# A change to a kernel

A Trainium2 kernel in raw Bass. Each change is traced through the code before it is run; then its result is given, and at the end why.

## The inputs

From the reference program:

~~~python
kernel_name = 'mk_gnn_resnorm_d2_gnn_r8_6564ee'
_drawn_inputs = setup_inputs
def setup_inputs(seed: int=0):
    np.random.seed(seed)
    _w = jnp.asarray
    def _rec_inputs():
        import jax
        import jax.numpy as jnp
        _gk = jax.random.key(seed)
        x = -0.000202 + 1 * jax.random.normal(jax.random.fold_in(_gk, 1), (12500, 256), jnp.float32)
        src = jax.random.randint(jax.random.fold_in(_gk, 2), (200000,), 0, 12500, jnp.int32)
        dst = jax.random.randint(jax.random.fold_in(_gk, 3), (200000,), 0, 12500, jnp.int32)
        _o = jnp.argsort(dst, stable=True)
        src = src[_o]
        dst = dst[_o]
        return (x, src, dst)
    x, src, dst = _rec_inputs()
    def _L0_gnn_setup():
        import jax, jax.numpy as jnp
        import numpy as np
        N_NODES = 3125
        N_EDGES = 50000
        D = 256
        key = jax.random.key(seed)
        k1, k2, k3, k4, k5 = jax.random.split(key, 5)
        feat = jax.random.normal(k1, (N_NODES, D), dtype=jnp.float32)
        src = jax.random.randint(k2, (N_EDGES,), 0, N_NODES, dtype=jnp.int32)
        dst = jax.random.randint(k3, (N_EDGES,), 0, N_NODES, dtype=jnp.int32)
        a = float(np.sqrt(6.0 / (D + D)))
        W1 = jax.random.uniform(k4, (D, D), minval=-a, maxval=a, dtype=jnp.float32)
        W2 = jax.random.uniform(k5, (D, D), minval=-a, maxval=a, dtype=jnp.float32)
        b = jnp.zeros((D,), dtype=jnp.float32)
        return {'feat': feat, 'W1': W1, 'W2': W2, 'b': b, 'src': src, 'dst': dst}
    _L0_gnn_all = _L0_gnn_setup()
    _L0_gnn_in = {k: v for k, v in _L0_gnn_all.items() if k in ('W1', 'W2', 'b')}
    del _L0_gnn_all
    def _L1_gnn_setup():
        import jax, jax.numpy as jnp
        import numpy as np
        N_NODES = 12500
        N_EDGES = 200000
        IN_DIM = 256
        OUT_DIM = 256
        key = jax.random.key(seed)
        k1, k2, k3 = jax.random.split(key, 3)
        x = jax.random.normal(k1, (N_NODES, IN_DIM), dtype=jnp.float32)
        limit = 0.1 * np.sqrt(6.0 / (IN_DIM + OUT_DIM))
        W = jax.random.uniform(k2, (OUT_DIM, IN_DIM), dtype=jnp.float32, minval=-limit, maxval=limit)
        b = jnp.zeros((OUT_DIM,), dtype=jnp.float32)
        edge_index = jax.random.randint(k3, (2, N_EDGES), 0, N_NODES, dtype=jnp.int64)
        return {'x': x, 'W': W, 'b': b, 'edge_index': edge_index}
    _L1_gnn_all = _L1_gnn_setup()
    _L1_gnn_in = {k: v for k, v in _L1_gnn_all.items() if k in ('W', 'b')}
    del _L1_gnn_all
    return {'x': x, 'src': src, 'dst': dst, 'L0_gnn_W1': _L0_gnn_in['W1'], 'L0_gnn_W2': _L0_gnn_in['W2'], 'L0_gnn_b': _L0_gnn_in['b'], 'L1_gnn_W': _L1_gnn_in['W'], 'L1_gnn_b': _L1_gnn_in['b']}
def setup_inputs(seed=0):
    import zlib
    import numpy as np
    out = dict(_drawn_inputs(seed))
    spreads = {'L0_gnn_b': (0.0, 0.8), 'L1_gnn_b': (0.0, 0.1)}
    factors = {'L0_gnn_W2': 3.893}
    for name, (base, spread) in spreads.items():
        noise = np.random.default_rng([zlib.crc32(name.encode()), seed]).standard_normal(out[name].shape)
        drawn = base * np.exp(spread * noise) if base else spread * noise
        out[name] = jnp.asarray(drawn.astype(out[name].dtype))
    for name, factor in factors.items():
        out[name] = (out[name] * factor).astype(out[name].dtype)
    return out
~~~

## The kernel

This version passes the check below. Parts that the changes do not touch are left out, as marked.

~~~python
import concourse.bass as bass
from concourse import mybir
from contextlib import ExitStack
F32, BF16, I32 = mybir.dt.float32, mybir.dt.bfloat16, mybir.dt.int32
ALU = mybir.AluOpType
ACT = mybir.ActivationFunctionType
AX = mybir.AxisListType
P = 128
D = 256
KF = D // P
NODES = 12500
EDGES = 200000
NW = -(-NODES // P)
NPAD = NW * P
LAST_ROWS = NODES - (NW - 1) * P
ROUNDS = NW // 2
U = 32
TILES = ROUNDS * U
GT = 8
GR = U // GT
GROUPS = TILES // GT
DW = D + 1
PITCH = 264
ACC_W = NW + 1
BLOCKS = -(-TILES // P)
FULL_TILES = EDGES // P
LAST_EDGES = EDGES - FULL_TILES * P
LAST_BLOCK_TILES = TILES - (BLOCKS - 1) * P
PAD_SRC = NPAD - 1
PAD_DST = NODES
HB = 16
PAIR = 2
SB = 4
STEP_BATCHES = 72
STEP_TILES = STEP_BATCHES * SB
SRC_BATCHES = (TILES - STEP_TILES) // HB
SPANS = 8
HI = NW
GPB = P // GT
LAST_K = 1
TURN_U = 20
MIX_U = 24
SPREAD_U = 2
LOOK_U = 14
AHEAD = 3
HOTS = 4
SUMS = 4
QT = U // 4
FINAL = -(-EDGES // P) - (ROUNDS - 1) * U
X_CHUNKS = [(w, min(w + 14, NW)) for w in range(-8, NW, 14)]
X_CHUNKS[0] = (0, X_CHUNKS[0][1])
RAW = U
DUMP = NPAD
SPILL_U = U - 4
SPILL_TILES = 3
SPILL_ROUNDS = ROUNDS - 2
SPILLS = [(i, SPILL_U + n) for i in range(1, 1 + SPILL_ROUNDS) for n in range(SPILL_TILES)]
STAGE = 16
RAW_FIRST = U - STAGE
SPILLS_FIRST = 76
SPILLS_A_CHUNK = 4
EARLY_ROUNDS = 2
EARLY = EARLY_ROUNDS * SPILL_TILES
STAGE_SLOT = [RAW_FIRST + (n - EARLY) % STAGE for n in range(STAGE)]
SPILLS_IN = [sum(STAGE_SLOT[n % STAGE] == u for n in range(len(SPILLS))) for u in range(U)]
def gnn(nc, x, src, dst, w1, w2, b0, wl, b1, out):
    table = [nc.dram_tensor("scaled_x", (NPAD, D), F32, kind="Internal").ap(),
             nc.dram_tensor("x1", (NPAD, D), F32, kind="Internal").ap()]
    spill = nc.dram_tensor("early_rows", (len(SPILLS) * P, D), F32, kind="Internal").ap()
    base_dram = nc.dram_tensor("group_bases", (BLOCKS * GPB,), I32, kind="Internal").ap()
    sums_dram = [nc.dram_tensor(f"sums{n}", (NPAD + P, DW), F32, kind="Internal").ap() for n in range(2)]
    with ExitStack() as ctx:
        def sb(name, shape, dt=F32):
            return ctx.enter_context(nc.sbuf_tensor(name, shape, dt))
        def sem(name):
            return ctx.enter_context(nc.semaphore(name))
        big = sb("big", [P, ACC_W * DW])
        acc = big[:, :].rearrange("p (w f) -> p w f", w=ACC_W)
        x_all = big[:, 0:NW * D].rearrange("p (w f) -> p w f", w=NW)
        ring = sb("ring", [P, U, PITCH])
        ring_flat = ring[:, :, :].rearrange("p u f -> p (u f)")
        nat = [ring_flat[:, n * BLOCKS * P:(n + 1) * BLOCKS * P] for n in range(2)]
        nat_i = [ring_flat[:, (2 + n) * BLOCKS * P:(3 + n) * BLOCKS * P].bitcast(I32) for n in range(2)]
        src_col = sb("src_col", [P, TILES + U], I32)
        dst_col = sb("dst_col", [P, TILES])
        dst_rel = sb("dst_rel", [P, TILES + AHEAD * GT])
        src_lo = sb("src_lo", [P, TILES], BF16)
        src_hi = sb("src_hi", [P, TILES + 2 * U], BF16)
# ... lines 89 to 92 left out
        dst_hot = hot_space
        digit_t = hot_space[:, :, :, :].rearrange("p b t n -> p (b t n)")[:, 0:TILES].bitcast(I32)
        lo_hot = [hot[:, n, :, 0:P, :] for n in range(2)]
        hi_hot = [hot[:, n, :, P:P + HI, :] for n in range(2)]
        steps = dst_rel[:, :].bitcast(BF16)[:, 0:3 * SB * (P + HI)].rearrange("p (n t j) -> p n t j", n=3, t=SB)
        halves = sb("halves", [P, 2, 2, D])
        step_digits = halves[:, :, :, :].rearrange("p s h f -> p (s h f)")[:, 0:2 * STEP_TILES].rearrange(
            "p (d t) -> p d t", d=2)
        idx = sb("idx", [P, U], I32)
        ident = sb("ident", [P, P])
        lower = sb("lower", [P, P])
        between = sb("between", [P, P])
        ones = sb("ones", [P, P])
        zeros = sb("zeros", [P, DW])
        dump_row = sb("dump_row", [P, 1])
        lane = sb("lane", [P, 1])
        epsilon = sb("epsilon", [P, 1])
        bounds = sb("bounds", [P, 2, BLOCKS])
        gmin = sb("gmin", [BLOCKS, GPB])
        gmax = sb("gmax", [BLOCKS, GPB])
        floor_i = sb("floor_i", [BLOCKS, GPB], I32)
        floor_late = sb("floor_late", [BLOCKS, GPB // GR, GR - LAST_K - 1], I32)
        floor_f = sb("floor_f", [BLOCKS, GPB])
        gmin_i = sb("gmin_i", [BLOCKS, GPB], I32)
        bad = sb("bad", [BLOCKS, 4])
        flag = sb("flag", [1, 1], I32)
        base_row = sb("base_row", [1, BLOCKS * GPB], I32)
        block_row = sb("block_row", [1, BLOCKS * GPB], I32)
        base_row_f = sb("base_row_f", [1, BLOCKS * GPB])
        here_mask = sb("here_mask", [P, 2, GROUPS])
        r = sb("r", [P, NW])
        r_edge = sb("r_edge", [P, RAW])
        early_src = r_edge[:, 0:EARLY].bitcast(I32)
        r_spill = sb("r_spill", [P, SPILL_TILES])
        root = sb("root", [P, NW])
        columns = sb("columns", [P, P])
        w1_s = sb("w1_s", [P, KF, D])
        w2_s = sb("w2_s", [P, KF, D])
        wt_s = sb("wt_s", [P, KF, D])
        b0_s = sb("b0_s", [P, D])
        b1_s = sb("b1_s", [P, D])
        x_t = [sb(f"x_t{n}", [P, D]) for n in range(2)]
        a_t = [sb(f"a_t{n}", [P, 2, KF, P]) for n in range(2)]
        out_t = [sb(f"out_t{n}", [P, D]) for n in range(2)]
        sums_t = sb("sums_t", [P, 2, DW])
        kept = sums_t[:, :, :].rearrange("p s f -> p (s f)").bitcast(BF16)
        spill_lo = kept[0:SPILL_ROUNDS, 0:SPILL_TILES * P]
        lo_turned = dst_col[:, 0:SPILL_TILES * P // 2].bitcast(BF16)
        ident_b = kept[:, SPILL_TILES * P:(SPILL_TILES + 1) * P]
        r_parts = kept[:, (SPILL_TILES + 1) * P:(SPILL_TILES + 1) * P + 3 * HI].rearrange("p (n h) -> p n h", n=3)
        spill_idx = [out_t[0][0:SPILL_ROUNDS, :].bitcast(I32), x_t[1][0:SPILL_ROUNDS, 0:P].bitcast(I32)]
        raw_idx = out_t[1][0:U, 0:P].bitcast(I32)
        raw_lo = out_t[1][0:U, P:P + P // 2].bitcast(BF16)
        found = a_t[0][:, :, :, :].rearrange("p h k n -> p (h k n)")[:, 0:4 * HI].rearrange("p (t h) -> p t h", t=4)
        r_rest = a_t[0][:, :, :, :].rearrange("p h k n -> p (h k n)")[:, 0:HI]
        raw_lo_turned = [a_t[1][:, n, :, :].rearrange("p k n -> p (k n)").bitcast(BF16) for n in range(2)]
        wl_s = [a_t[n][:, 0, :, :] for n in range(2)]
        e = [sb(f"e{n}", [P, D]) for n in range(2)]
        spill_found = dst_col[:, 2 * P:2 * P + SPILL_TILES * HI].rearrange("p (t h) -> p t h", t=SPILL_TILES)
        step_rows = [e[n][:, 0:HI] for n in range(2)]
# ... lines 153 to 156 left out
        banks = ctx.enter_context(nc.psum_tensor("banks", [P, 8, 512], F32))
        def group_sum(buf):
            return banks[:, buf, 0:DW]
# ... lines 160 to 177 left out
        bad_summed = sem("bad_summed")
        bases_made = sem("bases_made")
        bases_stored = sem("bases_stored")
        bases_loaded = sem("bases_loaded")
        bases_float = sem("bases_float")
        bases_spread = sem("bases_spread")
# ... lines 184 to 204 left out
        r_taken = sem("r_taken")
        ring_ones = sem("ring_ones")
        x_scaled_act = sem("x_scaled_act")
        x_scaled = sem("x_scaled")
        table_stored = [sem(f"table_stored{c}") for c in range(len(X_CHUNKS))]
        acc_zeroed_act = sem("acc_zeroed_act")
        acc_zeroed = sem("acc_zeroed")
# ... lines 212 to 216 left out
        groups_added = sem("groups_added")
        act_turn = sem("act_turn")
        x_in = [sem(f"x_in{n}") for n in range(2)]
        sums_in = sem("sums_in")
# ... lines 221 to 244 left out
        def group_no(layer, i, k):
            return layer * GROUPS + i * GR + k
        def node_no(layer, m):
            return layer * ROUNDS + m
        def load_x_rows(eng, layer, w, s):
            if layer == 1:
                eng.dma_start(x_t[s][:, :], table[1][bass.ds(w * P, P), :]).then_inc(x_in[s], 16)
            elif isinstance(w, int) and w == NW - 1:
                eng.dma_start(x_t[s][0:LAST_ROWS, :], x[w * P:NODES, :]).then_inc(x_in[s], 16)
            else:
                eng.dma_start(x_t[s][:, :], x[bass.ds(w * P, P), :]).then_inc(x_in[s], 16)
        @block.sync
        def _(sp):
            for n in range(EARLY_ROUNDS):
                first = ((1 + n) * U + SPILL_U) * P
                sp.dma_start(early_src[:, n * SPILL_TILES:(n + 1) * SPILL_TILES],
                             src[first:first + SPILL_TILES * P].rearrange("(u e) -> e u", e=P),
                             allow_slow_non_contiguous=True).then_inc(early_src_loaded, 16)
            for s in range(2):
                sp.sem_inc(stored[s], 16)
            sp.wait_ge(edges_padded, 1)
            for n, edges in enumerate((src, dst)):
                whole = (BLOCKS - 1) * P
                v = nat_i[n].rearrange("p (b e) -> p b e", b=BLOCKS)
                sp.dma_start(v[:, 0:BLOCKS - 1, :],
                             edges[0:whole * P].rearrange("(b p e) -> p b e", p=P, e=P)).then_inc(edges_loaded[n], 16)
                sp.dma_start(v[0:FULL_TILES - whole, BLOCKS - 1, :],
                             edges[whole * P:FULL_TILES * P].rearrange("(p e) -> p e", e=P)).then_inc(edges_loaded[n], 16)
                sp.dma_start(v[FULL_TILES - whole:FULL_TILES - whole + 1, BLOCKS - 1, 0:LAST_EDGES],
                             edges[FULL_TILES * P:EDGES].rearrange("(p e) -> p e", p=1)).then_inc(edges_loaded[n], 16)
            kept_idx = src[U * P:(1 + SPILL_ROUNDS) * U * P].rearrange("(i u e) -> i u e", u=U, e=P)
            sp.dma_start(spill_idx[0], kept_idx[:, SPILL_U:SPILL_U + 2, :]).then_inc(early_idx_loaded, 16)
            sp.dma_start(spill_idx[1], kept_idx[:, SPILL_U + 2, :]).then_inc(early_idx_loaded, 16)
            sp.dma_start(raw_idx, src[0:U * P].rearrange("(u e) -> u e", e=P)).then_inc(early_idx_loaded, 16)
            sp.wait_ge(x_padded, 1)
            x_rows = x[0:(NW - 1) * P, :].rearrange("(w p) f -> p w f", p=P)
            sp.dma_start(x_all[:, 0:NW - 1, :], x_rows).then_inc(x_loaded, 16)
            sp.dma_start(x_all[0:LAST_ROWS, NW - 1, :], x[(NW - 1) * P:NODES, :]).then_inc(x_loaded, 16)
            sp.dma_start(w1_s[:, :, :], w1.rearrange("(k p) n -> p k n", p=P)).then_inc(weights_loaded, 16)
            sp.dma_start(w2_s[:, :, :], w2.rearrange("(k p) n -> p k n", p=P)).then_inc(weights_loaded, 16)
            sp.dma_start(wl_s[0].rearrange("p a b -> p (a b)"), wl[0:P, :]).then_inc(weights_loaded, 16)
            sp.dma_start(wl_s[1].rearrange("p a b -> p (a b)"), wl[P:D, :]).then_inc(weights_loaded, 16)
            sp.dma_start(b0_s[:, :], b0.rearrange("(a n) -> a n", a=1).to_broadcast([P, D])).then_inc(weights_loaded, 16)
            sp.dma_start(b1_s[:, :], b1.rearrange("(a n) -> a n", a=1).to_broadcast([P, D])).then_inc(weights_loaded, 16)
            def store_spill(n):
                sp.wait_ge(rows_in[STAGE_SLOT[n % STAGE]], 16 * (n // STAGE + 1))
                sp.dma_start(spill[n * P:(n + 1) * P, :],
                             ring[:, STAGE_SLOT[n % STAGE], 0:D]).then_inc(spilled[n % STAGE], 16)
            for n in range(SPILLS_FIRST):
                store_spill(n)
            sp.wait_ge(bases_made, 1)
            sp.dma_start(base_dram.rearrange("(b j) -> b j", b=BLOCKS), gmin_i[:, :]).then_inc(bases_stored, 16)
            sp.wait_ge(bases_stored, 16)
            sp.dma_start(base_row[:, :], base_dram.rearrange("(a n) -> a n", a=1)).then_inc(bases_loaded, 16)
            for c, (first, end) in enumerate(X_CHUNKS):
                sp.wait_ge(x_scaled, c + 1)
                sp.dma_start(table[0][first * P:end * P, :].rearrange("(w p) f -> p w f", p=P),
                             x_all[:, first:end, :]).then_inc(table_stored[c], 16)
                for n in range(SPILLS_FIRST + c * SPILLS_A_CHUNK, SPILLS_FIRST + (c + 1) * SPILLS_A_CHUNK):
                    store_spill(n)
            for n in range(SPILLS_FIRST + len(X_CHUNKS) * SPILLS_A_CHUNK, len(SPILLS)):
                store_spill(n)
            sp.wait_ge(lookup_made, 1)
            def load_x(layer, m, w, s):
                load_x_rows(sp, layer, w, s)
            def store(layer, m, w, s):
                sp.wait_ge(out_ready[s], node_no(layer, m) + 1)
                if layer == 0:
                    sp.dma_start(table[1][bass.ds(w * P, P), :], out_t[s][:, :]).then_inc(stored[s], 16)
                elif isinstance(w, int) and w == NW - 1:
                    sp.dma_start(out[w * P:NODES, :], out_t[s][0:LAST_ROWS, :]).then_inc(stored[s], 16)
                else:
                    sp.dma_start(out[bass.ds(w * P, P), :], out_t[s][:, :]).then_inc(stored[s], 16)
            def next_pair(layer, m, loads=False):
                if loads:
                    sp.wait_ge(var_ready, node_no(layer, m) + 1)
                    for s in range(2):
                        load_x(layer, m + 1, 2 * m + 2 + s, s)
                for s in range(2):
                    store(layer, m, 2 * m + s, s)
            def layer_end(layer):
                for s in range(2):
                    sp.wait_ge(stored[s], 16 * ((layer + 1) * ROUNDS + 1))
                if layer == 0:
                    sp.sem_inc(table1_whole, 1)
            def sum_rows(layer, s, w):
                sp.dma_start(sums_t[:, s, :], sums_dram[layer][bass.ds(w * P, P), :]).then_inc(sums_in, 16)
            sp.wait_ge(flag_made, 1)
# ... lines 333 to 365 left out
        def _(g):
# ... lines 367 to 387 left out
            nc.gpsimd.affine_select(out=lower[:, :], in_=lower[:, :], compare_op=ALU.is_gt, fill=0.0, base=0,
                                    pattern=[[-1, P]], channel_multiplier=1).then_inc(consts_made, 1)
            for n, (value, offset) in enumerate(((0.25, 0), (-0.25, 1), (0.25, 1 - P))):
                g.wait_ge(consts_made, 14 + n)
                nc.gpsimd.affine_select(out=between[:, :], in_=between[:, :], compare_op=ALU.not_equal, fill=value,
                                        base=offset, pattern=[[-1, P]], channel_multiplier=1).then_inc(consts_made, 1)
            def gather_quarter(layer, i, q, end=U):
                g.wait_ge(idx_ready, (layer * ROUNDS + i) * 4 + q + 1)
                g.sem_inc(gather_turn, 1)
                for u in range(q * QT, min((q + 1) * QT, end)):
                    if layer == 0 and SPILL_U <= u < SPILL_U + SPILL_TILES:
                        continue
                    g.indirect_dma_start(ring[:, u, 0:D], None, table[layer],
                                         bass.IndirectOffsetOnAxis(ap=idx[:, u:u + 1], axis=0)).then_inc(rows_in[u], 16)
            def gather_raw(u):
                g.indirect_dma_start(ring[:, u, 0:D], None, x,
                                     bass.IndirectOffsetOnAxis(ap=idx[:, u:u + 1], axis=0)).then_inc(rows_in[u], 16)
            def gather_spill(n):
                i, u = SPILLS[n]
                if n >= STAGE:
                    g.wait_ge(spilled[n % STAGE], 16 * (n // STAGE))
                src_idx = early_src[:, n:n + 1] if n < EARLY else src_col[:, i * U + u:i * U + u + 1]
                g.indirect_dma_start(ring[:, STAGE_SLOT[n % STAGE], 0:D], None, x,
                                     bass.IndirectOffsetOnAxis(ap=src_idx, axis=0)
                                     ).then_inc(rows_in[STAGE_SLOT[n % STAGE]], 16)
            g.wait_ge(early_src_loaded, 16 * EARLY_ROUNDS)
            for n in range(EARLY):
                gather_spill(n)
            g.wait_ge(idx_ready, 4)
            g.wait_ge(step_digits_made, 1)
            for n in range(EARLY, len(SPILLS)):
                gather_spill(n)
            for u in range(RAW_FIRST):
                gather_raw(u)
            for u in range(RAW_FIRST, RAW):
                g.wait_ge(spilled[STAGE_SLOT.index(u)], 16 * SPILLS_IN[u])
                gather_raw(u)
            for c in range(len(X_CHUNKS)):
                g.wait_ge(table_stored[c], 16)
            g.wait_ge(flag_made, 1)
            disordered = g.value_load(flag[0:1, 0:1], min_val=0, max_val=1)
# ... lines 429 to 440 left out
            with g.Else():
                g.wait_ge(sums_zeroed, 64)
                for u in range(RAW):
                    g.wait_ge(rows_in[u], 16 * (SPILLS_IN[u] + 1))
                g.sem_inc(tile_over, 1)
                for layer in range(2):
                    if layer == 1:
                        g.wait_ge(table1_whole, 1)
                    with g.Fori(0, TILES) as t:
                        g.wait_ge(one_idx_ready, layer * TILES + t + 1)
                        g.sem_inc(gather_turn, 1)
                        g.indirect_dma_start(ring[:, 0, 0:D], None, table[layer],
                                             bass.IndirectOffsetOnAxis(ap=idx[:, 0:1], axis=0)).then_inc(row_in, 16)
                        g.wait_ge(comb_ready, layer * TILES + t + 1)
                        g.sem_inc(gather_turn, 1)
                        g.indirect_dma_start(sums_dram[layer],
                                             bass.IndirectOffsetOnAxis(ap=idx[:, 1:2], axis=0), ring[:, 1, 0:DW], None,
                                             compute_op=ALU.add).then_inc(row_added, 16)
                        g.wait_ge(row_added, 16 * (layer * TILES + t + 1))
                        g.sem_inc(tile_over, 1)
        @block.scalar
        def _(act):
            for n in range(2):
                act.wait_ge(edges_turned, 1 + n)
                cols = banks[:, 4 * n:4 * n + 4, :].rearrange("p a b -> p (a b)")[:, 0:TILES]
                nc.scalar.copy((src_col[:, 0:TILES], dst_col[:, :])[n], cols).then_inc(edges_in_cols, 1)
            act.wait_ge(consts_made, 17)
            act.drain()
            nc.scalar.copy(src_col[:, TILES:TILES + U], src_col[:, 0:U])
            nc.scalar.copy(idx[:, :], src_col[:, 0:U]).then_inc(idx_ready, 4)
            def step_batch(n, third):
                act.wait_ge(steps_used, n + 1)
                act.sem_inc(act_turn, 1)
                for t in range(SB):
                    for digit, (first, size) in enumerate(((0, P), (P, HI))):
                        last = nc.scalar.activation(steps[:, third, t, first:first + size], columns[:, 0:size], ACT.Sign,
                                                    bias=step_digits[:, digit, bass.ds(n * SB + t, 1)], scale=-1.0)
                last.then_inc(steps_made, 1)
            act.wait_ge(step_digits_made, 1)
            with act.Fori(0, STEP_BATCHES // 3) as b:
                for third in range(3):
                    step_batch(3 * b + third, third)
            act.wait_ge(degree_ready, 1)
            nc.scalar.activation(root[:, :], r[:, :], ACT.Sqrt).then_inc(degree_rooted, 1)
            act.wait_ge(r_made, 1)
            act.wait_ge(x_loaded, 32)
            for first, end in X_CHUNKS:
                for w in range(end - (end - first) * 2 // 5, end):
                    last = nc.scalar.activation(x_all[:, w, :], x_all[:, w, :], ACT.Copy, scale=r[:, w:w + 1])
                last.then_inc(x_scaled_act, 1)
            act.wait_ge(w_turned, 1)
            nc.scalar.copy(wt_s[:, :, :], banks[:, 0, :].rearrange("p (k o) -> p k o", k=KF)).then_inc(w_copied, 1)
            for c, (first, end) in enumerate(X_CHUNKS):
                act.wait_ge(table_stored[c], 16)
                whole = big[:, first * D:end * D].rearrange("p (w f) -> p w f", f=D)
                last = nc.scalar.copy(whole, zeros[:, 0:D].unsqueeze(1).to_broadcast([P, end - first, D]))
            last.then_inc(acc_zeroed_act, 1)
            def refill(layer, i, q):
                act.wait_ge(groups_done, group_no(layer, i, q) + 1)
                act.sem_inc(act_turn, 1)
                nc.scalar.copy(idx[:, q * QT:(q + 1) * QT],
                               src_col[:, bass.ds(i * U + U + q * QT, QT)]).then_inc(idx_ready, 1)
            def clear_sums(m):
                act.wait_ge(mixed, 2 * m + 2)
                act.sem_inc(act_turn, 1)
                nc.scalar.copy(acc[:, bass.ds(2 * m, 2), :],
                               zeros[:, :].unsqueeze(1).to_broadcast([P, 2, DW])).then_inc(acc_zeroed, 1)
            def take_sums(m, sums):
                act.sem_inc(act_turn, 1)
                nc.scalar.copy(halves[:, :, 0, :], sums[:, :, 0:D]).then_inc(sums_taken, 1)
            def take_turned(layer, m):
                parts = 2 if layer == 0 else 1
                for s in range(2):
                    act.wait_ge(halves_turned, 2 * node_no(layer, m) + s + 1)
                    if s == 0:
                        act.wait_ge(projected, 2 * node_no(layer, m) + 2)
                    act.sem_inc(act_turn, 1)
                    nc.scalar.copy(a_t[s][:, 0:parts, :, :].rearrange("p h k n -> p (h k n)"),
                                   turned[s][:, 0:parts * D]).then_inc(a_ready[s], 1)
            def roots(layer, m, loads=False):
                if layer == 0:
                    act.wait_ge(square_ready, m + 1)
                    nc.scalar.activation(pair[2], pair[1], ACT.Sqrt).then_inc(norm_ready, 1)
                act.wait_ge(var_ready, node_no(layer, m) + 1)
                nc.scalar.activation(pair[3], mv[:, :, 1], ACT.Sqrt, bias=epsilon[:, 0:1]).then_inc(var_rooted, 1)
                if loads:
                    for s in range(2):
                        load_x_rows(nc.scalar, layer, 2 * m + 2 + s, s)
            def round_(layer, i, finish):
                for q in range(4):
                    if finish and q == LAST_K + 1:
                        if layer == 0:
                            clear_sums(i - 1)
                        else:
                            act.wait_ge(groups_added, group_no(layer, i, LAST_K + 1) + SUMS)
                            take_sums(i - 1, acc[:, bass.ds(2 * i - 2, 2), :])
                        take_turned(layer, i - 1)
                    refill(layer, i, q)
                    if finish and q == LAST_K + 1:
                        roots(layer, i - 1, loads=True)
            def load_spill(i):
                nc.scalar.dma_start(ring[:, SPILL_U:SPILL_U + SPILL_TILES, 0:D],
                                    spill[bass.ds(i * SPILL_TILES * P, SPILL_TILES * P), :].rearrange(
                                        "(n p) f -> p n f", p=P)).then_inc(spill_back, 16)
            act.wait_ge(flag_made, 1)
            disordered = act.value_load(flag[0:1, 0:1], min_val=0, max_val=1)
            with act.If(disordered == 0):
                for layer in range(2):
                    round_(layer, 0, False)
                    if layer == 0:
# ... lines 551 to 556 left out
                        for i in range(SPILL_ROUNDS, ROUNDS):
                            round_(layer, i, True)
                    else:
                        with act.Fori(1, ROUNDS) as i:
                            round_(layer, i, True)
                    if layer == 0:
                        clear_sums(ROUNDS - 1)
                    else:
                        act.wait_ge(groups_added, 2 * GROUPS + SUMS)
                        take_sums(ROUNDS - 1, acc[:, NW - 2:NW, :])
                    take_turned(layer, ROUNDS - 1)
                    roots(layer, ROUNDS - 1)
            with act.Else():
                for layer in range(2):
                    with act.Fori(0, TILES) as t:
                        act.wait_ge(tile_over, layer * TILES + t + 1)
                        act.sem_inc(act_turn, 1)
                        nc.scalar.copy(idx[:, 0:1], src_col[:, bass.ds(t, 1)]).then_inc(one_idx_ready, 1)
                    with act.Fori(0, ROUNDS) as m:
# ... lines 576 to 581 left out
        def _(v):
            def ordered():
                v.drain()
            def hot_batch(n, batch, half):
                v.wait_ge(hot_used, n + 1)
                for digit, hots, size in ((src_lo, lo_hot, P), (src_hi, hi_hot, HI)):
                    vals = digit[:, bass.ds(batch * HB, HB)].rearrange("p (a c) -> p a c", c=PAIR)
                    shape = [P, HB // PAIR, size, PAIR]
                    last = nc.vector.tensor_tensor(hots[half], vals.unsqueeze(2).to_broadcast(shape),
                                                   count_to[:, 0:size, :].unsqueeze(1).to_broadcast(shape), ALU.is_equal)
                last.then_inc(hot_made, 1)
            v.sem_inc(groups_added, SUMS)
            last_block = (BLOCKS - 1) * P
            nc.vector.memset(nat_i[0][:, last_block:last_block + P], PAD_SRC)
            nc.vector.memset(nat_i[1][:, last_block:last_block + P], PAD_DST).then_inc(edges_padded, 1)
            nc.vector.memset(x_all[:, NW - 1, :], 0.0).then_inc(x_padded, 1)
            for n in range(2):
                v.wait_ge(edges_loaded[n], 48)
                nc.vector.tensor_copy(nat[n], nat_i[n]).then_inc(edges_float, 1)
            ordered()
            by_tile = nat[1].rearrange("p (b e) -> p b e", b=BLOCKS)
            nc.vector.tensor_reduce(bounds[:, 0, :], by_tile, AX.X, ALU.min)
            nc.vector.tensor_reduce(bounds[:, 1, :], by_tile, AX.X, ALU.max).then_inc(bounds_made, 1)
# ... lines 605 to 612 left out
            ordered()
            for n, digit in enumerate((src_lo, src_hi)):
                last = nc.vector.tensor_scalar(step_digits[:, n, :], digit[:, TILES - STEP_TILES:TILES], 0.5, None,
                                               ALU.subtract)
# ... lines 617 to 619 left out
            hot_batch(1, 1, 1)
            with v.Fori(1, SRC_BATCHES // 2) as b:
                for half in range(2):
                    hot_batch(2 * b + half, 2 * b + half, half)
            v.wait_ge(bounds_turned, 1)
            for n, to in enumerate((gmin, gmax)):
                from_tiles = banks[0:BLOCKS, n, 0:P].rearrange("b (j t) -> b j t", t=GT)
                last = nc.vector.tensor_reduce(to[:, :], from_tiles, AX.X, (ALU.min, ALU.max)[n])
            last.then_inc(bounds_read, 1)
            ordered()
            nc.vector.tensor_copy(gmin_i[:, :], gmin[:, :]).then_inc(bases_made, 1)
            v.wait_ge(steps_used, STEP_BATCHES + 3)
            nc.vector.tensor_copy(step_rows[0], step_sums)
            ordered()
            nc.vector.tensor_tensor(step_rows[1][:, 1:HI], step_sums[:, 1:HI], step_rows[0][:, 0:HI - 1], ALU.subtract)
            nc.vector.tensor_tensor(step_rows[1][:, 0:1], step_sums[:, 0:1], step_rows[0][:, HI - 1:HI],
                                    ALU.add).then_inc(step_diffs_made, 1)
            v.wait_ge(counts_whole, 1)
            nc.vector.tensor_scalar(r[:, :], hist, 1.0, None, ALU.max).then_inc(degree_ready, 1)
            v.wait_ge(degree_rooted, 1)
            nc.vector.reciprocal(r[:, :], root[:, :]).then_inc(r_made, 1)
            ordered()
            v.wait_ge(x_loaded, 32)
            for c, (first, end) in enumerate(X_CHUNKS):
                for w in range(first, end - (end - first) * 2 // 5):
                    nc.vector.tensor_scalar(x_all[:, w, :], x_all[:, w, :], r[:, w:w + 1], None, ALU.mult)
                ordered()
                v.wait_ge(x_scaled_act, c + 1)
                v.sem_inc(x_scaled, 1)
            v.wait_ge(w_turned, 1)
            v.wait_ge(early_idx_loaded, 48)
            for n in range(2):
                nc.vector.tensor_scalar(spill_idx[n], spill_idx[n], P - 1, None, ALU.bitwise_and)
            nc.vector.tensor_scalar(raw_idx, raw_idx, P - 1, None, ALU.bitwise_and)
            nc.vector.tensor_copy(ident_b, ident[:, :])
            nc.vector.tensor_copy(r_parts[:, 0, :], r[:, :])
            nc.vector.memset(src_hi[:, TILES:TILES + 2 * U], 0.0)
            ordered()
            nc.vector.tensor_copy(spill_lo[:, 0:2 * P], spill_idx[0])
            nc.vector.tensor_copy(spill_lo[:, 2 * P:3 * P], spill_idx[1])
            nc.vector.tensor_copy(raw_lo, raw_idx)
            nc.vector.tensor_tensor(r_rest, r[:, :], r_parts[:, 0, :], ALU.subtract)
            ordered()
            nc.vector.tensor_copy(r_parts[:, 1, :], r_rest)
            ordered()
            nc.vector.tensor_tensor(r_rest, r_rest, r_parts[:, 1, :], ALU.subtract)
            ordered()
            nc.vector.tensor_copy(r_parts[:, 2, :], r_rest).then_inc(lookup_made, 1)
            ordered()
            nc.vector.tensor_copy(floor_f[:, :], floor_i[:, :])
            ordered()
            nc.vector.tensor_copy(floor_f[:, :].rearrange("b (i k) -> b i k", k=GR)[:, :, LAST_K + 1:],
                                  floor_late[:, :, :])
            ordered()
            nc.vector.tensor_tensor(gmax[:, :], gmax[:, :], gmin[:, :], ALU.subtract)
# ... lines 675 to 683 left out
            nc.vector.tensor_scalar(flag[:, :], banks[0:1, 2, 0:1], 0.0, None, ALU.is_gt).then_inc(flag_made, 1)
            v.wait_ge(bases_loaded, 16)
            nc.vector.tensor_scalar(block_row[:, :], base_row[:, :], P - 1, None, ALU.bitwise_and)
            ordered()
            nc.vector.tensor_copy(base_row_f[:, :], block_row[:, :]).then_inc(bases_float, 1)
            ordered()
            nc.vector.tensor_scalar(block_row[:, :], base_row[:, :], P.bit_length() - 1, None, ALU.arith_shift_right)
            v.wait_ge(edges_in_cols, 2)
            nc.vector.tensor_copy(digit_t, dst_col[:, :])
# ... lines 693 to 699 left out
            v.wait_ge(bases_spread, 1)
            for n, keep in enumerate((ALU.is_le, ALU.is_gt)):
                nc.vector.tensor_scalar(here_mask[:, n, :], banks[:, 7, P:P + GROUPS], lane[:, 0:1], None, keep)
            nc.vector.tensor_copy(lane_row, count_to[:, :, 0])
            ordered()
            def turn_lo(n, turned_lo, cols):
                v.wait_ge(lo_spread, n + 1)
                nc.vector.tensor_scalar(turned_lo, turned[0][:, 0:cols], lane[:, 0:1], None,
                                        ALU.is_equal).then_inc(lo_taken, 1)
            def find_r(n, space, first_tile, count, to):
                shape = [P, count, HI]
                nc.vector.tensor_tensor(space, src_hi[:, bass.ds(first_tile, count)].unsqueeze(2).to_broadcast(shape),
                                        count_to[:, 0:HI, 0].unsqueeze(1).to_broadcast(shape), ALU.is_equal)
                ordered()
                v.wait_ge(r_spread, n + 1)
                nc.vector.tensor_tensor(space, space, turned[1][:, 0:count * HI].rearrange("p (t h) -> p t h", t=count),
                                        ALU.mult)
                ordered()
                nc.vector.tensor_reduce(to, space, AX.X, ALU.add).then_inc(r_taken, 1)
            def group_hot(first_tile, buf, raw=False, early=False):
# ... lines 720 to 723 left out
                if raw:
                    ordered()
                    scale = r_edge[:, first_tile:first_tile + GT].unsqueeze(2).to_broadcast([P, GT, P])
                    last = nc.vector.tensor_tensor(dst_hot[:, buf, :, :], dst_hot[:, buf, :, :], scale, ALU.mult)
                if early:
# ... lines 729 to 733 left out
            for n in range(RAW // 4 + 1):
                if n < RAW // 4:
                    turn_lo(n, raw_lo_turned[n % 2], 4 * P)
                if n > 0:
                    find_r(n - 1, found, 4 * (n - 1), 4, r_edge[:, 4 * (n - 1):4 * n])
                    ordered()
            nc.vector.memset(big[:, NW * D:ACC_W * DW], 0.0)
            for g in range(AHEAD):
                group_hot(g * GT, g, raw=True)
            def load_block(i, k):
                return v.value_load(block_row[0:1, bass.ds(i * GR + k, 1)], min_val=0, max_val=NW - 1)
            def add_group(layer, i, k, block):
                v.wait_ge(groups_done, group_no(layer, i, k) + 1)
                for n in range(2):
                    here = big[:, bass.ds((block + n) * DW, DW)]
                    last = nc.vector.scalar_tensor_tensor(here, group_sum(k), here_mask[:, n, bass.ds(i * GR + k, 1)],
                                                          here, ALU.mult, ALU.add)
                last.then_inc(groups_added, 1)
            def mix(m, sums):
                two = bass.ds(2 * m, 2)
                nc.vector.scalar_tensor_tensor(pair[0], sums[:, :, D], 0.0, r[:, two], ALU.is_gt, ALU.mult)
                for s in range(2):
                    v.wait_ge(x_in[s], 16 * (m + 1))
                    nc.vector.scalar_tensor_tensor(halves[:, s, 0, :], x_t[s][:, :], root[:, bass.ds(2 * m + s, 1)],
                                                   sums[:, s, 0:D], ALU.mult, ALU.add)
                    nc.vector.tensor_tensor(halves[:, s, 1, :], x_t[s][:, :], sums[:, s, 0:D],
                                            ALU.mult).then_inc(mixed, 1)
                ordered()
            def finish_sums(layer, m, sums):
                for s in range(2):
                    v.wait_ge(stored[s], 16 * (node_no(layer, m) + 1))
                if layer == 0:
# ... lines 766 to 777 left out
                    ordered()
                    v.sem_inc(square_ready, 1)
                else:
                    nc.vector.tensor_scalar(pair[0], sums[:, :, D], 1.0, None, ALU.add)
                    ordered()
# ... lines 783 to 796 left out
            def moments(layer, m):
# ... lines 798 to 812 left out
                ordered()
                v.sem_inc(var_ready, 1)
            def norm(layer, m):
                v.wait_ge(var_rooted, node_no(layer, m) + 1)
                nc.vector.reciprocal(pair[3], pair[3])
                ordered()
                for s in range(2):
                    nc.vector.tensor_scalar(out_t[s][:, :], out_t[s][:, :], mv[:, s, 0:1], scal[:, 6 + s:7 + s],
                                            ALU.subtract, ALU.mult).then_inc(out_ready[s], 1)
                ordered()
# ... lines 823 to 864 left out
            with v.Else():
                v.wait_ge(acc_zeroed_act, 1)
                ordered()
                v.sem_inc(acc_zeroed, 1)
                for layer in range(2):
                    with v.Fori(0, TILES) as t:
# ... lines 871 to 890 left out
                        ordered()
                        v.sem_inc(comb_ready, 1)
                    with v.Fori(0, ROUNDS) as m:
                        v.wait_ge(sums_in, 32 * (node_no(layer, m) + 1))
# ... lines 895 to 900 left out
        def _(pe):
            pe.sem_inc(hot_used, 2)
            pe.sem_inc(steps_used, 3)
            pe.sem_inc(projected, 2)
            pe.wait_ge(consts_made, 17)
            def turn_edges(n):
                pe.wait_ge(edges_float, n + 1)
                for b in range(BLOCKS):
                    rows = P if b < BLOCKS - 1 else LAST_BLOCK_TILES
                    last = nc.tensor.transpose(banks[:, 4 * n + b // 4, (b % 4) * P:(b % 4) * P + rows],
                                               nat[n][0:rows, b * P:(b + 1) * P], ident[0:rows, 0:rows])
                last.then_inc(edges_turned, 1)
            def hist_batch(n, half, first, last_one):
                pe.wait_ge(hot_made, n + 1)
                for t in range(HB):
                    last = nc.tensor.matmul(hist, lo_hot[half][:, t // PAIR, :, t % PAIR],
                                            hi_hot[half][:, t // PAIR, :, t % PAIR],
                                            start=first and t == 0, stop=last_one and t == HB - 1)
                last.then_inc(hot_used, 1)
            def step_batch(n, third, first, last_one):
                pe.wait_ge(steps_made, n + 1)
                for t in range(SB):
                    last = nc.tensor.matmul(step_sums, steps[:, third, t, 0:P], steps[:, third, t, P:P + HI],
                                            start=first and t == 0, stop=last_one and t == SB - 1)
                last.then_inc(steps_used, 1)
            turn_edges(0)
# ... lines 927 to 929 left out
            for n in range(2):
                last = nc.tensor.transpose(banks[0:BLOCKS, n, 0:P], bounds[:, n, :], ident[:, :])
            last.then_inc(bounds_turned, 1)
            pe.wait_ge(edges_in_cols, 2)
            def span(n, first, last_one):
                per_span, steps_per_span = SRC_BATCHES // SPANS, STEP_BATCHES // SPANS
                for k in range(per_span):
                    hist_batch(n * per_span + k, k % 2, first and k == 0, False)
                    if k < steps_per_span:
                        step_batch(n * steps_per_span + k, k % 3, first and k == 0,
                                   last_one and k == steps_per_span - 1)
            span(0, True, False)
# ... lines 942 to 947 left out
            pe.wait_ge(weights_loaded, 96)
            for o, half in enumerate(wl_s):
                for k in range(KF):
                    last = nc.tensor.transpose(banks[:, 0, k * D + o * P:k * D + (o + 1) * P], half[:, k, :], ident[:, :])
            last.then_inc(w_turned, 1)
            pe.wait_ge(bad_counted, 1)
            nc.tensor.matmul(banks[0:1, 2, 0:1], bad[:, 0:1], ones[0:BLOCKS, 0:1],
                             start=True, stop=True).then_inc(bad_summed, 1)
            pe.wait_ge(bases_float, 1)
            nc.tensor.matmul(banks[:, 7, P:P + GROUPS], ones[0:1, :], base_row_f[:, 0:GROUPS],
                             start=True, stop=True).then_inc(bases_spread, 1)
            def spread_lo(pick, rows, cols, place):
                return nc.tensor.matmul(turned[0][:, place:place + cols], pick, rows, start=True, stop=True)
            def look_up(n, turned_lo, count):
                pe.wait_ge(lo_taken, n + 1)
                for t in range(count):
                    for part in range(3):
                        last = nc.tensor.matmul(turned[1][:, t * HI:(t + 1) * HI], turned_lo[:, t * P:(t + 1) * P],
                                                r_parts[:, part, :], start=part == 0, stop=part == 2)
                last.then_inc(r_spread, 1)
# ... lines 968 to 979 left out
            def turn_halves(layer, m):
                for s in range(2):
                    if layer == 0:
                        pe.wait_ge(mixed, 2 * m + s + 1)
                    elif s == 0:
                        pe.wait_ge(sums_taken, m + 1)
                    for h in range(2 if layer == 0 else 1):
                        for k in range(KF):
                            place = (h * KF + k) * P
                            last = nc.tensor.transpose(turned[s][:, place:place + P], halves[:, s, h, k * P:(k + 1) * P],
                                                       ident[:, :])
                    last.then_inc(halves_turned, 1)
            def products(layer, m):
                weights = (w1_s, w2_s) if layer == 0 else (wt_s,)
                for s in range(2):
                    pe.wait_ge(a_ready[s], node_no(layer, m) + 1)
                    parts = [(a_t[s][:, h, k, :], w[:, k, :]) for h, w in enumerate(weights) for k in range(KF)]
                    for n, (left, right) in enumerate(parts):
                        last = nc.tensor.matmul(project[s], left, right, start=n == 0, stop=n == len(parts) - 1)
                    last.then_inc(projected, 1)
            def round_(layer, i, finish, end=U, mix_u=MIX_U):
                for k in range(GR):
                    pe.wait_ge(dst_hot_made, group_no(layer, i, k) + 1)
                    pe.wait_ge(groups_added, group_no(layer, i, k) + 1)
                    tiles = range(k * GT, min((k + 1) * GT, end))
                    for u in tiles:
                        if SPILL_U <= u < SPILL_U + SPILL_TILES and layer == 0 and finish:
                            pe.wait_ge(spill_back, 16 * i)
                        elif SPILL_U <= u < SPILL_U + SPILL_TILES:
                            pe.wait_ge(rows_in[u], 16 * (SPILLS_IN[u] + layer + i + 1))
                        else:
                            rounds_before = layer * (ROUNDS if u < FINAL else ROUNDS - 1) + i
                            pe.wait_ge(rows_in[u], 16 * (SPILLS_IN[u] + rounds_before + 1))
# ... lines 1013 to 1052 left out
def same(ring):
    return ring[:, 2, 0:P]
_INS = ["x", "src", "dst", "L0_gnn_W1", "L0_gnn_W2", "L0_gnn_b", "L1_gnn_W", "L1_gnn_b"]
def kernel(**inputs):
# ... lines 1057 to 1062 left out
    for name in _INS:
        a = np.ascontiguousarray(inputs[name])
        arrays[f"in_{name}"] = a
        args.append(nc.dram_tensor(f"in_{name}", a.shape, mb.dt.from_np(a.dtype), kind="ExternalInput").ap())
    result = nc.dram_tensor("result", (NODES, D), mb.dt.float32, kind="ExternalOutput").ap()
# ... lines 1068 to 1071 left out
~~~

## The check

Each version is built for the chip and then run in the instruction-level simulator with its race detector on. The run must end, and the outputs must be finite and agree with the reference within bounds. A version can fail by a data race, a semaphore race, a deadlock, NaN or inf, wrong values, a read of memory that it has not written, or a refusal by the build. The simulator fills memory that was never written with NaN and refuses most reads of bytes that still belong to an earlier tile.

## Change 1, to the kernel above

~~~diff
--- before.py
+++ after.py
@@ -57,8 +57,6 @@
 SPILLS = [(i, SPILL_U + n) for i in range(1, 1 + SPILL_ROUNDS) for n in range(SPILL_TILES)]
 STAGE = 16
 RAW_FIRST = U - STAGE
-SPILLS_FIRST = 76
-SPILLS_A_CHUNK = 4
 EARLY_ROUNDS = 2
 EARLY = EARLY_ROUNDS * SPILL_TILES
 STAGE_SLOT = [RAW_FIRST + (n - EARLY) % STAGE for n in range(STAGE)]
@@ -290,19 +288,7 @@
                 sp.wait_ge(rows_in[STAGE_SLOT[n % STAGE]], 16 * (n // STAGE + 1))
                 sp.dma_start(spill[n * P:(n + 1) * P, :],
                              ring[:, STAGE_SLOT[n % STAGE], 0:D]).then_inc(spilled[n % STAGE], 16)
-            for n in range(SPILLS_FIRST):
-                store_spill(n)
-            sp.wait_ge(bases_made, 1)
-            sp.dma_start(base_dram.rearrange("(b j) -> b j", b=BLOCKS), gmin_i[:, :]).then_inc(bases_stored, 16)
-            sp.wait_ge(bases_stored, 16)
-            sp.dma_start(base_row[:, :], base_dram.rearrange("(a n) -> a n", a=1)).then_inc(bases_loaded, 16)
-            for c, (first, end) in enumerate(X_CHUNKS):
-                sp.wait_ge(x_scaled, c + 1)
-                sp.dma_start(table[0][first * P:end * P, :].rearrange("(w p) f -> p w f", p=P),
-                             x_all[:, first:end, :]).then_inc(table_stored[c], 16)
-                for n in range(SPILLS_FIRST + c * SPILLS_A_CHUNK, SPILLS_FIRST + (c + 1) * SPILLS_A_CHUNK):
-                    store_spill(n)
-            for n in range(SPILLS_FIRST + len(X_CHUNKS) * SPILLS_A_CHUNK, len(SPILLS)):
+            for n in range(len(SPILLS)):
                 store_spill(n)
             sp.wait_ge(lookup_made, 1)
             def load_x(layer, m, w, s):
@@ -482,12 +468,26 @@
                     step_batch(3 * b + third, third)
             act.wait_ge(degree_ready, 1)
             nc.scalar.activation(root[:, :], r[:, :], ACT.Sqrt).then_inc(degree_rooted, 1)
+            act.wait_ge(bases_made, 1)
+            nc.scalar.dma_start(base_dram.rearrange("(b j) -> b j", b=BLOCKS), gmin_i[:, :]).then_inc(bases_stored, 16)
+            def store_table(c, first, end):
+                act.wait_ge(x_scaled, c + 1)
+                act.sem_inc(act_turn, 1)
+                act.wait_ge(x_scaled_act, c + 1)
+                nc.scalar.dma_start(table[0][first * P:end * P, :].rearrange("(w p) f -> p w f", p=P),
+                                    x_all[:, first:end, :]).then_inc(table_stored[c], 16)
             act.wait_ge(r_made, 1)
             act.wait_ge(x_loaded, 32)
-            for first, end in X_CHUNKS:
+            for c, (first, end) in enumerate(X_CHUNKS):
                 for w in range(end - (end - first) * 2 // 5, end):
                     last = nc.scalar.activation(x_all[:, w, :], x_all[:, w, :], ACT.Copy, scale=r[:, w:w + 1])
                 last.then_inc(x_scaled_act, 1)
+                if c == 0:
+                    act.wait_ge(bases_stored, 16)
+                    nc.scalar.dma_start(base_row[:, :], base_dram.rearrange("(a n) -> a n", a=1)).then_inc(bases_loaded, 16)
+                else:
+                    store_table(c - 1, *X_CHUNKS[c - 1])
+            store_table(len(X_CHUNKS) - 1, *X_CHUNKS[-1])
             act.wait_ge(w_turned, 1)
             nc.scalar.copy(wt_s[:, :, :], banks[:, 0, :].rearrange("p (k o) -> p k o", k=KF)).then_inc(w_copied, 1)
             for c, (first, end) in enumerate(X_CHUNKS):
@@ -644,7 +644,6 @@
                 for w in range(first, end - (end - first) * 2 // 5):
                     nc.vector.tensor_scalar(x_all[:, w, :], x_all[:, w, :], r[:, w:w + 1], None, ALU.mult)
                 ordered()
-                v.wait_ge(x_scaled_act, c + 1)
                 v.sem_inc(x_scaled, 1)
             v.wait_ge(w_turned, 1)
             v.wait_ge(early_idx_loaded, 48)
~~~

### Trace

1. The diff, in order.
 - Constants: SPILLS_FIRST and SPILLS_A_CHUNK go.
 - SP: `store_spill` now runs for all n. The base store, the base load and the eight table stores leave this queue (base_dram, gmin_i, base_row, table[0], x_all; bases_stored, bases_loaded, table_stored).
 - ACT: the same transfers arrive after `degree_rooted`, with waits on bases_made, x_scaled and x_scaled_act, plus an act_turn increment per chunk.
 - Vector: `v.wait_ge(x_scaled_act, c + 1)` goes.

2. Constants. NW = 98, ROUNDS = 49, TILES = 1568 and SPILL_ROUNDS = 47, so len(SPILLS) = 141. Before, SP stored 76 spills, then 8 x 4 = 32, then 33, which is 141. After, `range(len(SPILLS))` is the same 141 in the same order. No printed line still uses the removed names.

3. Can SP block, now that it stores every spill in one loop? Spill n = 0 waits for rows_in[26] >= 16, n = 16 for rows_in[26] >= 32, and n = 140 (140 // 16 = 8, slot 16 + (12 - 6) = 22) for rows_in[22] >= 144. Inside `gather_spill`, gather n waits, from n = 16 on, only for `spilled[n % STAGE]` at 16 * (n // 16), given by the store 16 places earlier. The gathers also wait for idx_ready and step_digits_made, neither of which needs SP beyond the edge loads, which SP issues first. The GpSimd waits on table_stored come after every raw gather. No cycle is visible.

4. Base store on ACT. `act.wait_ge(bases_made, 1)` follows `degree_ready`. Vector makes bases_made with the gmin_i copy, before degree_ready in its program, so the wait is met. The load of base_row sits after `act.wait_ge(bases_stored, 16)`. The Trainium skill's page on DMA says a full completion count is what orders a dependent DMA, and 16 is the full count here. ACT may issue a hardware-generated plain copy, so the operands are legal.

5. Table stores on ACT. X_CHUNKS is (0,6), (6,20), ..., (90,98), eight chunks.
 - Chunk 0: ACT scales w = 4, 5 and raises x_scaled_act to 1, then loads base_row.
 - Chunk 1: 14 * 2 // 5 = 5, so ACT scales w = 15..19, then `store_table(0, 0, 6)` waits for x_scaled >= 1 and x_scaled_act >= 1.
 - The last call waits for 8 and 8.

 Does the store read columns that Vector has not finished? Vector drains before `v.sem_inc(x_scaled, 1)`. For ACT's own share, the increment is on the last activation of the chunk, ScalarE is FIFO, and the explicit wait on x_scaled_act covers completion. Each threshold grows in step with one incrementing engine, so the counts close.

6. Zeroing of big. ACT later copies zeros over `big[:, first * D:end * D]` after `act.wait_ge(table_stored[c], 16)`. The store's read is over before the overwrite. The tables are still waited for by GpSimd as well, through all eight table_stored.

7. The removed Vector wait. What else did it order? Vector's scaling touches w below ACT's share, so columns are disjoint. `nc.vector.memset(big[:, NW * D:ACC_W * DW], 0.0)` starts at column 25088, just past x_all. r is not rewritten after `r_made`. Nothing printed needs the old wait for data.

8. The moved SP block also carried order: Vector's `v.wait_ge(bases_loaded, 16)`. Before, SP reached the base store only after store_spill(0..75), each of which waited for rows_in. So bases_loaded told Vector that gathers 0..75 had landed. After, bases_loaded comes from ACT, whose printed predecessors are edges_turned, consts_made, step_digits_made, steps_used, degree_ready, bases_made, r_made, x_loaded and bases_stored. None of those waits on rows_in or spilled. Which Vector writes leaned on that?

9. Candidates among the bytes that gathers 0..75 use.
 - src_col: no printed writer after ACT's copies.
 - Ring slots 16..31: no printed Vector write to their columns 0:D at this stage, once nat is turned.
 - `early_src = r_edge[:, 0:EARLY].bitcast(I32)`, EARLY = 6: the index column of gathers 0..5, read by `src_idx = early_src[:, n:n + 1]`.

 Vector writes r_edge with `find_r(n - 1, found, 4 * (n - 1), 4, r_edge[:, 4 * (n - 1):4 * n])`. At n = 1 the tensor_reduce writes r_edge columns 0..3, at n = 2 columns 4..7. These are the very bytes that hold the indices of gathers 0..5.

10. Does another chain put gathers 0..5 before those writes?
 - Vector in find_r waits for r_spread, and in turn_lo for lo_spread. r_spread follows lo_taken, which is Vector's own. lo_spread is made in unprinted PE lines; nothing is assumed about them.
 - w_turned follows weights_loaded = 96. Those loads are issued before SP's spill loop.
 - early_idx_loaded, edges_loaded and x_loaded are likewise SP loads placed before store_spill(0).
 - bases_spread follows bases_float, which is Vector's own.
 - GpSimd: consts_made is raised before the gathers, so it says nothing of their index reads. The later GpSimd waits on spilled and table_stored release GpSimd, not Vector.
 - x_scaled and x_scaled_act flow between ACT and Vector only.
 - ACT's w_copied follows the issue of the table stores, with no wait on rows_in.

 Vector reaches find_r without any printed wait that descends from rows_in[26..31] or spilled. SP does wait for them, but its next signal towards Vector comes later, through the x_t loads.

11. Could queue order rescue it? GpSimd issues these gathers early, so in time they likely end long before Vector writes r_edge. That is likelihood, not order: the overview page of the Trainium skill says engines run independently and meet only through semaphores. The index read and the overwrite are left unordered by the printed code.

12. Other users of the lost order. The reload of spill rows is preceded by `g.wait_ge(spilled[STAGE_SLOT.index(u)], 16 * SPILLS_IN[u])` before raw gathers, then rows_in, PE and groups_done, though the exact place of load_spill is among unprinted lines. group_hot and round_ are partly unprinted, and no finding is drawn from them.

13. Weighing. The data of the moved stores is well guarded, and no hang, numeric change or illegal operand appears. The one fault found is Vector's write of r_edge[:, 0:6] against the index reads of gathers 0..5, formerly ordered only through SP's spill waits ahead of bases_loaded. An unprinted PE wait could still order it. The forecast is a data race on r_edge.

Verdict before the run: it fails with a data race (chance of passing: 30 in 100).

### Result

The version failed with a data race.

~~~text
RaceCondition: Single-core race (core 0)
WRITE(r_edge) without proper synchronization with prior op READ(r_edge) that updates rows_in26 to 16, but this WRITE only waited on rows_in26 >= 0.
Prior Instruction I-643 :  PL DMACopy out=[dt.float32@ring_set+6864:[[8448, 128], [1, 256]]] in=[dt.float32@in_x_set:[[256, 12500], [1, 256]], dt.int32@r_edge_set:[[32, 128], [1, 1]], R[Pool_last_index_641]] queue=qPoolDynamic mode=Copy oob_is_err=True cce_op=AluOpType.bypass single_packet=False ant_dge_precooked=False  update:S[rows_in26]+=16
Current Instruction I-2887 : DVE TensorReduce out=[dt.float32@r_edge_set:[[32, 128], [1, 4]]] in=[dt.float32@a_t0_set:[[512, 128], [98, 4], [1, 98]]] op=AluOpType.add axis=AxisListType.X  update:S[r_taken]++1
~~~

## Trying a fix

Steps 8 to 10 of the trace found this fault. The WRITE is the TensorReduce of `find_r` into r_edge columns 0..3. The READ is gather 0, whose `early_src` index precedes its raise of rows_in26 to 16. Vector must itself wait for rows_in[26..31] at 16.

~~~diff
--- before.py
+++ after.py
@@ -731,4 +731,6 @@
                         last = nc.vector.tensor_scalar(row, row, r_spill[:, n:n + 1], None, ALU.mult)
                 last.then_inc(dst_hot_made, 1)
+            for n in range(EARLY):
+                v.wait_ge(rows_in[STAGE_SLOT[n]], 16)
             for n in range(RAW // 4 + 1):
                 if n < RAW // 4:
~~~

`STAGE_SLOT[0..5]` is 26..31, so all six index reads end before columns 0..5 are written. The next increment of each slot follows a wait on `spilled`, whose store waited for the first 16, so the new waits race with no later count. The early gathers need nothing from Vector at this point, so no hang is expected. The remaining risk is another order, in left-out lines, that was lost with the old `bases_loaded` chain. Chance of passing: 82 in 100.

The patched version passed the check.

The pass confirms that the waits of Vector on slots 26 to 31 close the reported race and block nothing in the simulator; it was not run on a chip. The patch cures the fault and keeps the whole change. It orders slightly more than the fault needs: `turn_lo(0, ...)`, which writes no r_edge, is held too. "Vector must itself wait" is too strong, since a separate tensor for early_src would also remove the conflict. The waits could also stand just before the first `find_r`.

## Why change 1 failed

Bytes that a gather still reads as indices may be rewritten only by an engine that a wait or an explicit drain orders after that gather's completion. Before the change, the SP queue supplied this: each of its first 76 spill stores waited on rows_in before SP issued the base load. The bases_loaded increment therefore carried that order to Vector, and the ACT queue gives it no such past.

On a chip the missing order is equally real: the overview page of the Trainium skill says engines synchronise only through semaphores. A late gather would read floats as row indices. Vector runs far later than the early gathers are issued, so actual damage is unlikely; not run.

The trace in hindsight. Steps 8 to 10 decided the case: the second meaning of bases_loaded, the shared columns, then the search for another chain. Recounted: 47 * 3 = 141 spills, 76 + 32 + 33 = 141, store 140 in slot 22 at threshold 144, eight chunks, 25088 = 98 * 256; all hold. Step 10 left the PE lines that raise lo_spread unread, and step 12 left load_spill's place; the message settles the first, since no chain reached the write. The pass of the patched version settles, for the checker, the moved stores of steps 4 to 6, the removed Vector wait of step 7 and the reload of step 12.

To carry over. When a transfer moves to another engine's queue, list what its semaphore also implied through the old queue's earlier waits, and check every buffer whose reuse leaned on that, here aliased index columns read by gathers.
